# A change to a kernel

A Trainium2 kernel in raw Bass. Each change is traced through the code before it is run; then its result is given, and at the end why.

## The inputs

The reference program's inputs, by name, type and shape:

~~~text
x: float32 [128, 64, 128]
ctx_1024: float32 [128, 64, 128]
L0_attn_Wq: float32 [128, 128]
L0_attn_bq: float32 [128]
L0_attn_Wk: float32 [128, 128]
L0_attn_bk: float32 [128]
L0_attn_Wv: float32 [128, 128]
L0_attn_bv: float32 [128]
L0_ffn_gate_W: float32 [8, 128]
L0_ffn_w1_e: float32 [8, 128, 512]
L0_ffn_w3_e: float32 [8, 128, 512]
L0_ffn_w2_e: float32 [8, 512, 128]
L0_ffn_w1_s: float32 [8, 128, 64]
L0_ffn_w3_s: float32 [8, 128, 64]
L0_ffn_w2_s: float32 [8, 64, 128]
~~~

## The kernel

This version passes the check below. Parts that the changes do not touch are left out, as marked.

~~~python
from contextlib import ExitStack
import concourse.bass as bass
from concourse import mybir
F32 = mybir.dt.float32
F32R = mybir.dt.float32r
BF16 = mybir.dt.bfloat16
I32 = mybir.dt.int32
U32 = mybir.dt.uint32
ACT = mybir.ActivationFunctionType
ALU = mybir.AluOpType
AX = mybir.AxisListType
ds = bass.ds
P = 128
B, S, D = 128, 64, 128
T = B * S
GT = 4
GN = GT * P
# ... lines 18 to 20 left out
E, F, K = 8, 512, 2
FC = F // P
NS, FS = 8, 64
SHARED = E
NB = T * K // P + E
EPS = 1e-5
Q_SCALE = float(D) ** -0.5
X_SCALE = 1.0 / S
ALPHA = 0.5
assert NS * FS == F and 2 * FC == E and NB % 4 == 0 and NG % 2 == 0 and NT <= 256 and 2 * P <= 256 and NB <= 256
class Done:
    def __init__(self, engine, sem, before=0):
        self.engine, self.sem, self.before, self.n = engine, sem, before, 0
# ... lines 34 to 41 left out
class Turns:
    def __init__(self, engine, sem, name, first):
        self.engine, self.sem, self.count = engine, sem, engine.alloc_register(name)
        engine.reg_mov(self.count, first)
    def wait(self, value):
        if isinstance(value, int):
# ... lines 48 to 55 left out
def decoder(nc, x, xT, ctx, ctxT, wqT, bq, wkT, bk, wvT, bv, gwT_in, w1_e, w3_e, w2_e, w1_s, w3_s, w2_s, out):
    stack = ExitStack()
    with stack:
        def sb(name, shape, dt=F32):
            return stack.enter_context(nc.sbuf_tensor(name, shape, dt))
# ... lines 61 to 65 left out
        bank = [*low, kv_bank[:, 0, :], kv_bank[:, 1, :], *high]
# ... lines 67 to 69 left out
        x2_rows = nc.dram_tensor("x2_rows", (T, D), F32, kind="Internal").ap()
        x2T_cols = nc.dram_tensor("x2T_cols", (D, T), F32, kind="Internal").ap()
        y_rows = nc.dram_tensor("y_rows", (T * K + NB * P, D), F32, kind="Internal").ap()
# ... lines 73 to 77 left out
        ident = sb("ident", [P, P])
# ... lines 79 to 81 left out
        src_tab = sb("src_tab", [P, NB], U32)
        dst_tab = sb("dst_tab", [P, NB], U32)
        w_at = sb("w_at", [P, NB], I32)
# ... lines 85 to 90 left out
        iota_blk = sb("iota_blk", [P, NB], BF16)
        first_slot = sb("first_slot", [P, NB])
        unused_row = sb("unused_row", [P, NB])
        pair_code = sb("pair_code", [P, NT * K], I32)
        attention(nc, sem, bank, locals())
        x2_all = sb("x2_all", [P, NT, D])
# ... lines 97 to 99 left out
def attention(nc, sem, bank, m):
# ... lines 101 to 107 left out
    w_hi, w_lo, w2, ident = m["w_hi"], m["w_lo"], m["w2"], m["ident"]
    top_v, top_i, minus_half = m["top_v"], m["top_i"], m["minus_half"]
    stack = ExitStack()
    with stack:
        def sb(name, shape, dt=F32):
            return stack.enter_context(nc.sbuf_tensor(name, shape, dt))
# ... lines 114 to 117 left out
        wT = sb("wT", [P, 3, D])
        gwT = sb("gwT", [P, E])
        bq_two = sb("bq_two", [2, GT * D])
        bq_hi = sb("bq_hi", [2, GT * D], F32R)
        bq_lo = sb("bq_lo", [2, GT * D])
        bq_hl = sb("bq_hl", [P, GT * D], F32R)
# ... lines 124 to 128 left out
        x_res = pair("x_res", [P, GT, D])
        c_in = pair("c_in", [P, GT, D])
# ... lines 131 to 133 left out
        eq = sb("eq", [P, GT, D])
# ... lines 135 to 138 left out
        v = pair("v", [P, GT, D])
        sc_a = sb("sc_a", [P, GT, P])
        sc_x = sb("sc_x", [P, GT, P])
        y1 = sb("y1", [P, GT, D])
        y2 = sb("y2", [P, GT, D])
        x1 = pair("x1_", [P, GT, D])
        x2 = pair("x2_", [P, GT, D])
# ... lines 146 to 164 left out
        y_ok, st_ok, mv_ok, ve_ok, rs_ok, moved_ok, xn_ok = (
            sems(f"{n}1 {n}2") for n in ("y_ok", "st_ok", "mv_ok", "ve_ok", "rs_ok", "moved_ok", "xn_ok"))
# ... lines 167 to 171 left out
        def later(g, n):
            return not isinstance(g, int) or g >= n
        def steps(engine, step, first, stages, split=None):
# ... lines 175 to 195 left out
        def _(sp):
# ... lines 197 to 199 left out
            def step(at):
# ... lines 201 to 205 left out
                if now := at(1):
                    g, gj, gp = now
                    if later(g, 2):
                        sp.wait_ge(y_ok[0], g - 1)
# ... lines 210 to 244 left out
        def _(pool):
            c = Done(pool, consts)
            c.add(nc.gpsimd.memset(ident[:, :], 0.0))
# ... lines 248 to 259 left out
            c.add(nc.gpsimd.affine_select(out=ident[:, :], in_=ident[:, :], compare_op=ALU.not_equal, fill=1.0,
# ... lines 261 to 273 left out
            iota(iota_blk[:, :], [[1, NB]], 0, 0)
            iota(first_slot[:, :], [[P, NB]], 0, 0)
            iota(unused_row[:, :], [[P, NB]], T * K, 1)
# ... lines 277 to 291 left out
            def normalise(n, g, y, to, gp):
                nc.gpsimd.tensor_tensor(to[:, :, :], y[:, :, :], over(mv[n][gp][:, :, 0], D),
# ... lines 294 to 296 left out
                nc.gpsimd.tensor_tensor(to[:, :, :], to[:, :, :], over(rs[n][gp][:, :], D),
                                        ALU.mult).then_inc(xn_ok[n], 1)
            def first_norm(g, gj, gp):
                if later(g, 2):
                    pool.wait_ge(y_ok[1], g - 1)
# ... lines 302 to 321 left out
        def _(pe):
# ... lines 323 to 325 left out
            def transposes(b, of):
                for t in range(GT):
                    last = nc.tensor.transpose(bank[b][:, t * P:(t + 1) * P], of(t), ident[:, :])
# ... lines 329 to 361 left out
            def scores(g, gj, gp):
                pe.wait_ge(kn_ok, g + 1)
                pe.wait_ge(qT_ok, g + 1)
                if later(g, 1):
                    pe.wait_ge(y_ok[0], g)
# ... lines 367 to 371 left out
            def turn_x1(g, gj, gp):
                pe.wait_ge(xn_ok[0], g + 1)
                if later(g, 1):
                    pe.wait_ge(y_ok[1], g)
# ... lines 376 to 424 left out
        def _(act):
            act.dma_start(bq_two[:, :].rearrange("a (j d) -> a j d", j=GT),
                          bq.rearrange("(a b n) -> a b n", a=1, b=1).broadcast_to([2, GT, D])).then_inc(bias_in, 16)
# ... lines 428 to 430 left out
            nc.scalar.activation(bq_hi[:, :], bq_two[:, :], ACT.Copy).then_inc(bhi_ok, 1)
            def split_hi(n):
                act.wait_ge(w_ld[n % 2], 32 * (n // 2 + 1))
                nc.scalar.activation(w_hi[:, n, :, :], w_in[n % 2][:, :, :], ACT.Copy).then_inc(hi_ok, 1)
# ... lines 435 to 458 left out
            def take_qT(g, gj, gp):
# ... lines 460 to 462 left out
                nc.scalar.activation(qT[gp][:, :], bank[0][:, :], ACT.Copy).then_inc(qT_ok, 1)
            def take_v(g, gj, gp):
# ... lines 465 to 467 left out
                nc.scalar.activation(v[gp][:, :, :].rearrange("p t d -> p (t d)"), bank[0][:, :],
                                     ACT.Copy).then_inc(v_ok, 1)
            def take_x1T(g, gj, gp):
# ... lines 471 to 473 left out
                nc.scalar.activation(x1T[:, :], bank[6][:, :], ACT.Copy).then_inc(x1T_ok, 1)
            def cross_block(g, gj, gp):
# ... lines 476 to 478 left out
                for own in (slice(0, S), slice(S, P)):
                    last = nc.scalar.activation(sc_x[own, :, own], tiles(5)[own, :, own], ACT.Copy, scale=X_SCALE)
                last.then_inc(sx_ok, 1)
            def take_x2T(g, gj, gp):
# ... lines 483 to 485 left out
                nc.scalar.activation(x2T[gp][:, :], bank[7][:, :], ACT.Copy).then_inc(x2T_ok, 1)
# ... lines 487 to 506 left out
        def _(dve):
# ... lines 508 to 537 left out
            def add_1(g, gj, gp):
# ... lines 539 to 546 left out
                last.then_inc(y_ok[0], 1)
            def add_2(g, gj, gp):
# ... lines 549 to 551 left out
                nc.vector.tensor_tensor(y2[:, :, :], tiles(6), x1[gp][:, :, :], ALU.add).then_inc(y_ok[1], 1)
            def stats(n, y, g, gj, gp):
                dve.wait_ge(y_ok[n], g + 1)
# ... lines 555 to 633 left out
            nc.vector.tensor_scalar(bq_lo[:, :], bq_lo[:, :], ident[0:2, 1:2], None, ALU.mult).then_inc(blo_ok, 1)
            dve.wait_ge(blo_ok, 2)
            nc.vector.scalar_tensor_tensor(bq_hl[0:2, :], bq_hi[:, :].bitcast(F32), ident[0:2, 0:1], bq_lo[:, :],
# ... lines 637 to 641 left out
def routing(nc, sem, bank, m):
# ... lines 643 to 650 left out
    with stack:
        def sb(name, shape, dt=F32):
            return stack.enter_context(nc.sbuf_tensor(name, shape, dt))
# ... lines 654 to 660 left out
        both = sb("both", [P, NT, E], BF16)
# ... lines 662 to 675 left out
        own = [sb(f"own{n}", [P, NB]) for n in range(2)]
        oh_row = [sb(f"oh_row{n}", [P, P], BF16) for n in range(2 * OC)]
        oh_blk = [sb(f"oh_blk{n}", [P, NB], BF16) for n in range(2 * OC)]
        sg = [sb(f"sg{n}", [P, GN]) for n in range(2)]
        hT = [[sb(f"hT{n}_{c}", [P, GN]) for c in range(FC)] for n in range(2)]
        found = sb("found", [P, NB])
        found_i = sb("found_i", [P, NB], I32)
        place = sb("place", [P, NB])
        moved = sb("moved", [P, NB])
        at_i = sb("at_i", [P, NB], I32)
        at_t = sb("at_t", [P, NB], I32)
        at_p = sb("at_p", [P, NB], I32)
        x2T = sb("r_x2T", [P, GN])
        x_hi = [sb(f"r_x_hi{n}", [P, GN], F32R) for n in range(2)]
        x_lo = [sb(f"r_x_lo{n}", [P, GN], F32R) for n in range(2)]
        x_ld = sem("r_x_ld")
        all_ld = sem("r_all_ld")
        x_hi_ok = sem("r_x_hi_ok")
        x_lo_ok = sem("r_x_lo_ok")
        y_ps = sem("r_y_ps")
# ... lines 696 to 723 left out
        def _(sp):
            def step(g, par, known):
                if later(known, 1):
                    sp.wait_ge(x_lo_ok, g)
# ... lines 728 to 731 left out
        def _(pool):
            def x_low(g, par):
                pool.wait_ge(x_hi_ok, g + 1)
                nc.gpsimd.tensor_tensor(x_lo[par][:, :], x2T[:, :], x_hi[par][:, :].bitcast(F32),
                                        ALU.subtract).then_inc(x_lo_ok, 1)
# ... lines 737 to 744 left out
        def _(pe):
# ... lines 746 to 750 left out
            def up(to, k, c, par):
                w = slice(c * P, (c + 1) * P)
                nc.tensor.matmul(to, w_hi[:, SHARED, k, w], x_hi[par][:, :], start=True, stop=False)
                nc.tensor.matmul(to, w_hi[:, SHARED, k, w], x_lo[par][:, :], start=False, stop=False)
                return nc.tensor.matmul(to, w_lo[:, SHARED, k, w], x_hi[par][:, :], start=False, stop=True)
            def down(g, c, par, known):
# ... lines 757 to 759 left out
                for t in range(GT):
                    last = nc.tensor.matmul(bank[4 + par][:, t * D:(t + 1) * D], hT[par][c][:, t * P:(t + 1) * P],
                                            w2[:, SHARED, c * D:(c + 1) * D],
                                            start=(c == 0 and t == 0), stop=(c == FC - 1),
                                            skip_group_check=True)
                if c == FC - 1:
                    last.then_inc(y_ps, 1)
            def table_of(g, c, known):
                pe.wait_ge(oh_ok, (g - OG0) * FC + c + 1)
                for q in range(OC):
                    at = c % 2 * OC + q
                    last = nc.tensor.matmul(bank[6][:, 0:NB], oh_row[at][:, :], oh_blk[at][:, :],
                                            start=known == OG0 and c == 0 and q == 0, stop=True, skip_group_check=True)
                last.then_inc(oh_used, 1)
            def step(g, par, known):
                for c in range(FC):
                    n = g * FC + c
                    if c == 0:
                        pe.wait_ge(x_lo_ok, g + 1)
# ... lines 779 to 794 left out
        def _(act):
            act.wait_ge(exp_in, 1)
            nc.scalar.activation(e8[:, :, :], e8[:, :, :], ACT.Exp).then_inc(exp_ok, 1)
            def x_high(g, par):
                act.wait_ge(x_ld, 16 * (g + 1))
                nc.scalar.activation(x_hi[par][:, :], x2T[:, :], ACT.Copy).then_inc(x_hi_ok, 1)
            def step(g, par, known):
                for c in range(FC):
# ... lines 803 to 807 left out
                    if c == 1 and (known is None or known + 1 < NG):
                        x_high(g + 1, 1 - par)
            x_high(0, 0)
            groups(act, step)
        @block.vector
        def _(dve):
# ... lines 814 to 862 left out
                last.then_inc(oh_ok, 1)
            def look_back(n):
                if n == 0:
                    dve.wait_ge(oh_used, NK // OC)
                    c_.link(nc.vector.tensor_copy(found[:, :], bank[6][:, 0:NB]))
                    c_.link(nc.vector.tensor_scalar(found_i[:, :], found[:, :].bitcast(I32), 16, None,
                                                    ALU.logical_shift_right))
                    c_.link(nc.vector.tensor_copy(place[:, :], found_i[:, :]))
                if n == 1:
                    c_.link(nc.vector.tensor_scalar(place[:, :], place[:, :], float(-CODE_0), None, ALU.add))
                    c_.add(nc.vector.scalar_tensor_tensor(moved[:, :], place[:, :], 0.0, unused_row[:, :],
                                                          ALU.is_lt, ALU.mult))
                    c_.add(nc.vector.tensor_scalar(at_i[:, :], place[:, :], 0.0, None, ALU.max))
                if n == 2:
                    c_.wait()
                    c_.add(nc.vector.tensor_tensor(dst_tab[:, :], place[:, :], moved[:, :], ALU.max))
                    c_.add(nc.vector.tensor_scalar(at_t[:, :], at_i[:, :], shift + 1, shift,
                                                   ALU.logical_shift_right, ALU.logical_shift_left))
                    c_.add(nc.vector.tensor_scalar(at_p[:, :], at_i[:, :], P - 1, None, ALU.bitwise_and))
                if n == 3:
                    c_.wait()
                    c_.add(nc.vector.tensor_tensor(src_tab[:, :], at_t[:, :], at_p[:, :], ALU.add))
            def add_shared(g, par):
                dve.wait_ge(all_ld, 16 * (g + 1))
                dve.wait_ge(y_ps, g + 1)
                at = x2_all[:, ds(g * GT, GT), :].rearrange("p t d -> p (t d)")
                nc.vector.scalar_tensor_tensor(at, bank[4 + par][:, :], ALPHA / NS, at, ALU.mult,
                                               ALU.add).then_inc(added, 1)
            def aside(n):
                if n == 0:
                    dve.wait_ge(exp_ok, 1)
                    c_.add(nc.vector.reduce_sum(den[:, :], e8[:, :, :], AX.X))
                if n == 1:
                    c_.wait()
                    c_.add(nc.vector.reciprocal(rden[:, :], den[:, :]))
                    c_.add(nc.vector.memset(own[0][:, :], 0.0))
                if n == 2:
                    c_.wait()
                    for k in range(K):
                        c_.add(nc.vector.scalar_tensor_tensor(gates[:, k, :], rden[:, :], 1.0 - ALPHA, e8[:, :, k],
                                                              ALU.mult, ALU.mult))
                if n >= 1:
                    e = n - 1
                    c_.wait()
                    c_.add(nc.vector.scalar_tensor_tensor(own[(e + 1) % 2][:, :], first_slot[:, :], end[:, e:e + 1],
                                                          own[e % 2][:, :], ALU.is_ge, ALU.add))
            def step(g, par, known):
                for c in range(FC):
                    n = g * FC + c
                    if paired(known):
                        one_hots(g, c, known)
                    dve.wait_ge(sg_ok, n + 1)
                    dve.wait_ge(u_ps, n + 1)
                    if c == 0 and later(known, 2):
                        dve.wait_ge(y_ps, g - 1)
                    nc.vector.tensor_tensor(hT[par][c][:, :], sg[c % 2][:, :], bank[2 + c % 2][:, :],
                                            ALU.mult).then_inc(hT_ok, 1)
                    if known is not None and known < 2:
                        place_of(known * FC + c)
                    if c == 1 and later(known, 2):
                        add_shared(g - 2, par)
                    if known is not None and known == OG1:
                        look_back(c)
                    if known is not None and known >= NG - 2:
                        aside((known - NG + 2) * FC + c)
            groups(dve, step)
            c_.wait()
            c_.add(nc.vector.tensor_scalar(w_at[:, :], own[(E - 1) % 2][:, :], float(F), None, ALU.mult))
            for g in range(NG - 2, NG):
                add_shared(g, g % 2)
def experts(nc, sem, bank, m):
    w_hi, w_lo, w2, ident = m["w_hi"], m["w_lo"], m["w2"], m["ident"]
    src_tab, dst_tab, w_at = m["src_tab"], m["dst_tab"], m["w_at"]
    x2_rows, y_rows = m["x2_rows"], m["y_rows"]
    stack = ExitStack()
    with stack:
        def sb(name, shape, dt=F32):
            return stack.enter_context(nc.sbuf_tensor(name, shape, dt))
        R = 4
        src = [sb(f"src{n}", [P, 1], U32) for n in range(R)]
# ... lines 943 to 950 stand in the diff
        src_ok = sem("e_src_ok")
        gathered = [sem(f"e_gathered{n}") for n in range(R)]
        scattered = [sem(f"e_scattered{n}") for n in range(R)]
        xT_ps = sem("e_xT_ps")
        x_hi_ok = sem("e_x_hi_ok")
        x_lo_ok = sem("e_x_lo_ok")
        g_ps = sem("e_g_ps")
        u_ps = sem("e_u_ps")
        sg_ok = sem("e_sg_ok")
        h_ok = sem("e_h_ok")
        hT_ps = sem("e_hT_ps")
# ... lines 962 to 967 stand in the diff
                step(b, b // R, b % R)
            with engine.Fori(2, NB // R - 2) as j:
                for r in range(R):
                    step(j * R + r, j, r, inner=True)
            for b in range(NB - 2 * R, NB + 3):
                step(b, b // R, b % R)
        @block.gpsimd
        def _(pool):
            src_turn = Turns(pool, src_ok, "n_src", 2 * R + 5 + 1)
            y_turn = Turns(pool, y_ok, "n_y", 2 * R - 3 + 1)
            def gather(b, r):
                src_turn.wait(b + 1)
                nc.gpsimd.indirect_dma_start(xg[r][:, :], None, x2_rows,
                                             bass.IndirectOffsetOnAxis(src[r][:, 0:1], 0)
                                             ).then_inc(gathered[r], 16)
            def scatter(b, r):
                y_turn.wait(b + 1)
                nc.gpsimd.indirect_dma_start(y_rows, bass.IndirectOffsetOnAxis(dst[r][:, 0:1], 0),
                                             y[r][:, :], None).then_inc(scattered[r], 16)
            for b in range(5):
                gather(b, b % R)
            def step(b, j, r, inner=False):
                if inner or b >= 3:
                    scatter(b - 3, (r - 3) % R)
                if inner or b + 5 < NB:
                    gather(b + 5, (r + 5) % R)
            steps(pool, step)
            for n in range(R):
                pool.wait_ge(scattered[n], 16 * (NB // R))
        @block.tensor
        def _(pe):
            at_reg = [pe.alloc_register(f"w_at{n}") for n in range(2)]
            w2_at_reg = [pe.alloc_register(f"w2_at{n}") for n in range(2)]
            def look_up(b, par):
                pe.reg_load(at_reg[par], w_at[0:1, ds(b, 1)])
            def weights_at(regs, par):
                return pe.snap(regs[par], min_val=0, max_val=(E - 1) * F)
            def product(to, x, at):
                def columns(w):
                    return w[:, :, :, :].rearrange("p e k f -> p (e k f)")[:, ds(at, F)]
                nc.tensor.matmul(to, x[0], columns(w_hi), start=True, stop=False)
# ... lines 1009 to 1035 stand in the diff
                    pe.wait_ge(h_ok, b)
                    for c in range(FC):
                        last = nc.tensor.transpose(bank[4 + other][:, c * P:(c + 1) * P],
                                                   h[other][:, c * P:(c + 1) * P], ident[:, :])
                    last.then_inc(hT_ps, 1)
# ... lines 1041 to 1050 stand in the diff
                if inner or b < NB:
                    pe.reg_mov(w2_at_reg[par], at_reg[par])
# ... lines 1053 to 1072 stand in the diff
            steps(act, step)
        @block.vector
# ... lines 1075 to 1083 stand in the diff
            take_x(0, 0)
            stage(R, 0)
            take_x(1, 1)
            def step(b, j, r, inner=False):
# ... lines 1088 to 1105 stand in the diff
def combine(nc, sem, bank, m):
    x2_all, gates, minus_half, y_rows, out_rows = m["x2_all"], m["gates"], m["minus_half"], m["y_rows"], m["out_rows"]
    group_rows = m["group_rows"]
    stack = ExitStack()
    with stack:
        def sb(name, shape, dt=F32):
            return stack.enter_context(nc.sbuf_tensor(name, shape, dt))
        def pair(name, shape):
            return [sb(f"{name}{n}", shape) for n in range(2)]
        R = 4
        def ring(name, shape):
            return [sb(f"{name}{n}", shape) for n in range(R)]
        yk = ring("yk", [P, GT, K, D])
        z = ring("z", [P, GT, D])
        mv = ring("f_mv", [P, GT, 2])
        ve = ring("f_ve", [P, GT])
        rs = ring("f_rs", [P, GT])
        shift = ring("f_shift", [P, GT])
        first = pair("first", [P, GT, D])
        part = pair("part", [P, GT, D])
        st = pair("f_st", [P, GT, 6])
        res = pair("res", [P, GT, D])
        y_ld = [sem(f"f_y_ld{n}") for n in range(R)]
        stored = [sem(f"f_stored{n}") for n in range(2)]
        first_ok, part_ok, z_ok, st_ok, mv_ok, ve_ok, rs_ok, shift_ok, res_ok = (
            sem(f"f_{n}") for n in "first_ok part_ok z_ok st_ok mv_ok ve_ok rs_ok shift_ok res_ok".split())
        block = stack.enter_context(nc.Block())
        def groups(engine, step):
            for g in range(R):
                step(g, 0, g)
            with engine.Fori(1, NG // R) as j:
                for r in range(R):
                    step(j * R + r, j, r)
        def later(g, n):
            return not isinstance(g, int) or g >= n
        @block.sync
        def _(sp):
            def load(g, r):
                sp.dma_start(yk[r][:, :, :, :].rearrange("p t k d -> p (t k) d"),
                             y_rows[ds(g * GN * K, GN * K), :].rearrange("(n p) d -> p n d", p=P)
                             ).then_inc(y_ld[r], 16)
            def store(g, par):
                sp.wait_ge(res_ok, g + 1)
                sp.dma_start(group_rows(out_rows, g), res[par][:, :, :]).then_inc(stored[par], 16)
            LAG = R + 2
            for g in range(R):
                load(g, g)
            for g in range(R, 2 * R):
                sp.wait_ge(part_ok, g - R + 1)
                load(g, g % R)
                if g >= LAG:
                    store(g - LAG, (g - LAG) % 2)
            with sp.Fori(2, NG // R) as j:
                for r in range(R):
                    g = j * R + r
                    sp.wait_ge(part_ok, g - R + 1)
                    load(g, r)
                    store(g - LAG, (r - LAG) % 2)
            for g in range(NG - LAG, NG):
                store(g, g % 2)
            for n in range(2):
                sp.wait_ge(stored[n], 16 * (NG // 2))
        @block.scalar
        def _(act):
            def normalise(g, r):
                act.wait_ge(shift_ok, g + 1)
                if later(g, 2):
                    act.wait_ge(stored[r % 2], stores_before(g, r))
                for t in range(GT):
                    last = nc.scalar.activation(res[r % 2][:, t, :], z[r][:, t, :], ACT.Identity,
                                                bias=shift[r][:, t:t + 1], scale=rs[r][:, t:t + 1])
                last.then_inc(res_ok, 1)
            def stores_before(g, r):
                return 16 * (g // 2) if isinstance(g, int) else 8 * (g - r % 2)
            def step(g, j, r):
                act.wait_ge(y_ld[r], 16 * (j + 1))
                if later(g, 2):
                    act.wait_ge(part_ok, g - 1)
                for t in range(GT):
                    last = nc.scalar.activation(first[r % 2][:, t, :], yk[r][:, t, 0, :], ACT.Copy,
# ... lines 1186 to 1249 left out
def kernel(**inputs):
# ... lines 1251 to 1256 left out
    def laid_out(name):
        if name in _TOKENS_LAST:
            return inputs[_TOKENS_LAST[name]].reshape(T, D).T
# ... lines 1260 to 1264 left out
    out = nc.dram_tensor("out_0_dram", (B, S, D), _mybir.dt.float32, kind="ExternalOutput").ap()
# ... lines 1266 to 1268 left out
~~~

## The check

Each version is built for the chip and then run in the instruction-level simulator with its race detector on. The run must end, and the outputs must be finite and agree with the reference within bounds. A version can fail by a data race, a semaphore race, a deadlock, NaN or inf, wrong values, a read of memory that it has not written, or a refusal by the build. The simulator fills memory that was never written with NaN and refuses most reads of bytes that still belong to an earlier tile. The race detector takes semaphore waits and drains, with what follows from them, as order. Queue order serves between TensorE's matmuls and transposes, except in the row-tile case below; on another engine it does not order a compute instruction's write after an earlier compute instruction's read, whatever the distance. It also counts as data races, when nothing orders them, two engines on one PSUM bank and 32-partition quadrant, reads included; two matmuls from different row tiles of one tiling mode into one bank and quadrant; and two Pool instructions in which different Q7 cores both read or both write the same 16 partitions, the cores being counted from each operand's start partition. A wait on an engine's compute instruction covers its earlier compute instructions. Most reads of SBUF or PSUM bytes last written under another tensor's name are refused, padding included.

## Change 1, to the kernel above

~~~diff
--- before.py
+++ after.py
@@ -943,8 +943,8 @@
         dst = [sb(f"dst{n}", [P, 1], U32) for n in range(R)]
         xg = [sb(f"xg{n}", [P, D]) for n in range(R)]
         y = [sb(f"e_y{n}", [P, D]) for n in range(R)]
-        x_hi = [sb(f"e_x_hi{n}", [P, P], F32R) for n in range(2)]
-        x_lo = [sb(f"e_x_lo{n}", [P, P], F32R) for n in range(2)]
+        x_hi = [sb(f"e_x_hi{n}", [P, P], F32R) for n in range(R)]
+        x_lo = [sb(f"e_x_lo{n}", [P, P], F32R) for n in range(R)]
         sg = [sb(f"e_sg{n}", [P, F]) for n in range(2)]
         h = [sb(f"e_h{n}", [P, F]) for n in range(2)]
         hT = [sb(f"e_hT{n}", [P, F]) for n in range(2)]
@@ -962,6 +962,10 @@
         hT_ok = sem("e_hT_ok")
         y_ps = sem("e_y_ps")
         y_ok = sem("e_y_ok")
+        def x_cols(r):
+            return bank[6 + (r + 1) % 2][:, 0:P]
+        def y_cols(r):
+            return bank[6 + r % 2][:, P:P + D]
         block = stack.enter_context(nc.Block())
         def steps(engine, step):
             for b in range(2 * R):
@@ -1009,27 +1013,29 @@
                 nc.tensor.matmul(to, x[1], columns(w_hi), start=False, stop=False)
                 return nc.tensor.matmul(to, x[0], columns(w_lo), start=False, stop=True)
             def transpose_x(b, j, r):
-                if not isinstance(b, int) or b >= 1:
-                    pe.wait_ge(x_lo_ok, b)
+                if not isinstance(b, int) or b >= 2:
+                    pe.wait_ge(x_lo_ok, b - 1)
+                if not isinstance(b, int) or b >= 7:
+                    pe.wait_ge(y_ok, b - 6)
                 pe.wait_ge(gathered[r], 16 * (j + 1))
-                nc.tensor.transpose(bank[7][:, 0:P], xg[r][:, :], ident[:, :]).then_inc(xT_ps, 1)
+                nc.tensor.transpose(x_cols(r), xg[r][:, :], ident[:, :]).then_inc(xT_ps, 1)
             look_up(0, 0)
-            for b in range(2):
+            for b in range(3):
                 transpose_x(b, 0, b)
             def step(b, j, r, inner=False):
                 par, other = r % 2, 1 - r % 2
                 if inner or b < NB:
                     at = weights_at(at_reg, par)
                     pe.wait_ge(x_lo_ok, b + 1)
-                    x = (x_hi[par][:, :], x_lo[par][:, :])
+                    x = (x_hi[r][:, :], x_lo[r][:, :])
                     if inner or b >= 2:
                         pe.wait_ge(sg_ok, b - 1)
                     product(bank[par][:, :], x, at * 2).then_inc(g_ps, 1)
                     if inner or b >= 2:
                         pe.wait_ge(h_ok, b - 1)
                     product(bank[2 + par][:, :], x, at * 2 + F).then_inc(u_ps, 1)
-                if inner or b + 2 < NB:
-                    transpose_x(b + 2, j + (r + 2) // R, (r + 2) % R)
+                if inner or b + 3 < NB:
+                    transpose_x(b + 3, j + (r + 3) // R, (r + 3) % R)
                 if inner or b + 1 < NB:
                     look_up(b + 1, other)
                 if inner or 1 <= b <= NB:
@@ -1041,10 +1047,11 @@
                 if inner or 2 <= b <= NB + 1:
                     before = weights_at(w2_at_reg, par)
                     pe.wait_ge(hT_ok, b - 1)
-                    if inner or b >= 3:
-                        pe.wait_ge(y_ok, b - 2)
+                    if inner or b + 3 >= NB and b >= 4:
+                        pe.wait_ge(x_lo_ok, min(b + 2, NB))
+                        pe.wait_ge(y_ok, b - 3)
                     for c in range(FC):
-                        last = nc.tensor.matmul(bank[6][:, 0:D], hT[par][:, c * P:(c + 1) * P],
+                        last = nc.tensor.matmul(y_cols(par), hT[par][:, c * P:(c + 1) * P],
                                                 w2[:, :, :].rearrange("p e f -> p (e f)")[:, ds(before + c * D, D)],
                                                 start=(c == 0), stop=(c == FC - 1))
                     last.then_inc(y_ps, 1)
@@ -1053,20 +1060,22 @@
             steps(pe, step)
         @block.scalar
         def _(act):
-            def x_high(b, par):
+            def x_high(b, r):
                 act.wait_ge(xT_ps, b + 1)
-                nc.scalar.activation(x_hi[par][:, :], bank[7][:, 0:P], ACT.Copy).then_inc(x_hi_ok, 1)
+                if not isinstance(b, int) or b >= 5:
+                    act.wait_ge(y_ps, b - 4)
+                nc.scalar.activation(x_hi[r][:, :], x_cols(r), ACT.Copy).then_inc(x_hi_ok, 1)
             for b in range(2):
                 x_high(b, b)
             def step(b, j, r, inner=False):
                 par, other = r % 2, 1 - r % 2
+                if inner or b + 2 < NB:
+                    x_high(b + 2, (r + 2) % R)
                 if inner or b < NB:
                     act.wait_ge(g_ps, b + 1)
                     if inner or b >= 2:
                         act.wait_ge(h_ok, b - 1)
                     nc.scalar.activation(sg[par][:, :], bank[par][:, :], ACT.Silu).then_inc(sg_ok, 1)
-                if inner or b + 2 < NB:
-                    x_high(b + 2, par)
                 if inner or 1 <= b <= NB:
                     act.wait_ge(hT_ps, b)
                     nc.scalar.activation(hT[other][:, :], bank[4 + other][:, :], ACT.Copy).then_inc(hT_ok, 1)
@@ -1075,9 +1084,9 @@
         def _(dve):
             def stage(b, r):
                 nc.vector.tensor_copy(src[r][:, :], src_tab[:, ds(b, 1)]).then_inc(src_ok, 1)
-            def take_x(b, par):
+            def take_x(b, r):
                 dve.wait_ge(x_hi_ok, b + 1)
-                nc.vector.tensor_tensor(x_lo[par][:, :], bank[7][:, 0:P], x_hi[par][:, :].bitcast(F32),
+                nc.vector.tensor_tensor(x_lo[r][:, :], x_cols(r), x_hi[r][:, :].bitcast(F32),
                                         ALU.subtract).then_inc(x_lo_ok, 1)
             for b in range(R):
                 stage(b, b)
@@ -1088,18 +1097,20 @@
                 par, other = r % 2, 1 - r % 2
                 if inner or b >= 3:
                     dve.wait_ge(y_ps, b - 2)
+                    if inner or b + 2 < NB:
+                        dve.wait_ge(x_hi_ok, b + 3)
                     at = (r - 3) % R
                     if inner or b >= 3 + R:
                         dve.wait_ge(scattered[at], 16 * (j - 1 + r // 3))
                     nc.vector.tensor_copy(dst[at][:, :], dst_tab[:, ds(b - 3, 1)])
-                    nc.vector.tensor_copy(y[at][:, :], bank[6][:, 0:D]).then_inc(y_ok, 1)
+                    nc.vector.tensor_copy(y[at][:, :], y_cols(at)).then_inc(y_ok, 1)
                 if inner or b < NB:
                     dve.wait_ge(sg_ok, b + 1)
                     dve.wait_ge(u_ps, b + 1)
                     nc.vector.tensor_tensor(h[par][:, :], sg[par][:, :], bank[2 + par][:, :],
                                             ALU.mult).then_inc(h_ok, 1)
                 if inner or b + 2 < NB:
-                    take_x(b + 2, par)
+                    take_x(b + 2, (r + 2) % R)
                 if inner or b + 5 < NB:
                     stage(b + 5, (r + 1) % R)
             steps(dve, step)
~~~

### Trace

1. Hunks in order.
- `x_hi` and `x_lo` grow from 2 to R=4 buffers.
- `x_cols(r)` is columns 0:128 of bank 7 (r even) or 6 (r odd). `y_cols(r)` is columns 128:256 of bank 6 (r even) or 7 (r odd).
- PE `transpose_x` waits on `x_lo_ok` b-1 and `y_ok` b-6, with three transposes ahead instead of two.
- The down product targets `y_cols(par)`, with `x_lo_ok` and `y_ok` waits in the loop and the tail.
- ACT `x_high` gains a `y_ps` wait and moves ahead of Silu.
- DVE `take_x` indexes by r, and the y copy waits on `x_hi_ok` b+3.

2. Space and operands. Four extra [128,128] 4-byte buffers add 2048 bytes per partition. Columns 0:256 of fp32 are 1 KiB of a 2 KiB bank, and banks 6 and 7 are used whole elsewhere. TensorE writes PSUM, while ACT and DVE read it with one PSUM operand each. These are legal.

3. Start of PE. Transpose 0 goes to bank 7, transpose 1 to bank 6. Transpose 2 returns to bank 7 behind `pe.wait_ge(x_lo_ok, b - 1)`, which is 1. That increment is `take_x(0)`, which itself waits for `x_high(0)`, so both readers of x(0) are done.

4. Can transpose b+3 overwrite or collide with anything in step b? For b even it goes to bank 6. The previous x there is x(b+1), and the wait is `x_lo_ok` >= b+2, which is `take_x(b+1)`. The last y there is y(b-4), and the wait is `y_ok` >= b-3, exactly that copy. The `b >= 7` guard starts at step 4, where y(0) is the first one needed. For b=20: transpose 23, bank 6, `x_lo_ok` 22, `y_ok` 17 (y(16)). The counts fit.

5. In the same step PE then writes y(b-2), also into bank 6 for b even, beside the fresh x(b+3). Could ACT read x(b+3) during that matmul? The Trainium skill's PSUM page makes a PE write against an ACT read of one bank and quadrant a collision even at disjoint columns. `act.wait_ge(y_ps, b - 4)` for x_high(b+3) asks for b-1, which is y(b-2) completed. Transposes 3 and 4 precede any y, and x_high(5) is the first with the wait (`y_ps` >= 1), matching y(0) in step 2. `take_x` follows `x_hi_ok`, so it is covered as well.

6. The chain for y starts with `start=(c == 0)` and clears written bits over the whole bank. The PSUM page says that only bits are cleared, so x(b+3) keeps its data. No x transpose lies between the four matmuls of a y chain, and the h transposes use banks 4 and 5. The sums are unharmed.

7. DVE step b copies y(b-3), bank 7 for b even. ACT may be reading x(b+2) there. The added `dve.wait_ge(x_hi_ok, b + 3)` orders that read first. The next PE write there is transpose b+4 in step b+1, waiting for `y_ok` b-2, this copy, and `x_lo_ok` b+3, the later `take_x(b+2)`. Bank 7 has no unordered pair.

8. ACT against older DVE reads: x_high(b+2) follows transpose b+2, which waited for `take_x(b)` and the copy of y(b-4-1), `y_ok` b-4. The other bank serves `take_x(b+1)` and y(b-4). That closes the ACT–DVE pair.

9. Reuse of the four-deep buffers. x_high(b+2) rewrites the slot of x(b-2). `xT_ps` b+3 comes from PE step b-1, after product(b-2) of step b-2, and a wait covers earlier instructions of that engine. Transpose b+2 also waited for `x_lo_ok` b+1, past take_x(b-2). `x_lo` is rewritten after `x_hi_ok` b+3 and inherits the same order. First reuse: x_high(4) needs transpose 4 in step 1, after product(0).

10. Gather reuse. gather(b+5) refills the slot of transpose(b+1). `stage(b+5)` comes after `take_x(b+2)`, and therefore after `xT_ps` b+3. The gather waits for that stage through `src_turn`. Its source index slot is covered because transpose(b+1) waited for `gathered`. Transpose b+3 needs a gather issued in Pool step b-2, so the longer lead is fed.

11. Deadlock by the new order? ACT step b first needs y(b-3) from PE step b-1. That y needs `hT_ok` b-2 from ACT step b-2 and, in the loop, `y_ok` b-4 and `x_lo_ok` b+1 from DVE step b-2. Transpose b+2 needs the same DVE step. DVE step b needs x_high(b+2), which is now ahead of Silu(b). PE step b needs only DVE step b-1 at these points. In step 2 ACT reads x(4), with no y wait. No cycle appears.

12. Tail, NB even. At b=NB-3 no transpose is left, and y(NB-5) goes to bank 7, last holding x(NB-2). `x_lo_ok` NB-1 covers that, and `y_ok` NB-6 covers y(NB-7). At b=NB-2, y(NB-4) goes to bank 6 with `x_lo_ok` NB, covering x(NB-1). Later steps keep NB, the total of increments.

13. Inside Fori, `min(b + 2, NB)` receives a register expression. NB is 8192*2/128+8=136, so j runs 2..31, b ends at 127, and b+2 reaches at most 129. The intended value is therefore b+2, and that wait merely repeats step 4's. How an expression compares with an integer is not shown. If the comparison chose NB, PE would wait for 136 at b=8 and hang, and if comparison were refused the build would stop. The printed lines do not settle this, so it remains the doubt.

14. Parities: PE in step b uses r for block b-2, and DVE uses `at`=(r-3)%4 for block b-3. Both give the block's parity, so the copy reads the bank that was written.

15. Weighing. No race, stale read or cycle was found. The riskiest access is ACT's read of x(b+3) beside the y(b-2) matmul in one bank, closed by `act.wait_ge(y_ps, b - 4)`. The remaining risk is `min` over a loop expression, which could turn into a hang or a build error. The forecast is a pass.

Verdict before the run: it passes the check (chance of passing: 66 in 100).

### Result

The version passed the check. It also gave the right result on a Trainium2 chip.

## Why change 1 passed

A near version failed with a data race:

~~~text
PsumBankConflict: PSUM bank conflict (core 0): PE WRITE(bank7) and the earlier DVE READ(bank7) both use PSUM bank 7, partitions 0-31, and nothing orders them: the earlier instruction is DVE instruction #1720 and engine PE is only synchronized with DVE instructions through #1719.
Prior Instruction I-6412 : DVE TensorTensor wait:S[e_x_hi_ok]>=135 out=[dt.float32r@e_x_lo2_set:[[128, 128], [1, 128]]] in=[dt.float32@bank7_set:[[512, 128], [1, 128]], dt.float32@e_x_hi2_set:[[128, 128], [1, 128]]] op=AluOpType.subtract  update:S[e_x_lo_ok]++1
[cut]
~~~

From that version to this one:

~~~diff
--- before.py
+++ after.py
@@ -1049,4 +1049,5 @@
                     pe.wait_ge(hT_ok, b - 1)
                     if inner or b + 3 >= NB and b >= 4:
+                        pe.wait_ge(x_lo_ok, min(b + 2, NB))
                         pe.wait_ge(y_ok, b - 3)
                     for c in range(FC):
~~~

The tightest place is the tail, where `transpose_x` stops. At `b=133` (`NB=136`) PE writes y(131) through `y_cols(1)`, bank 7 columns 128:256, while x(134) sits in columns 0:128 of that bank.

In the loop, `transpose_x(b + 3, ...)` runs before the down product and waits for `x_lo_ok` b+2. At 133 there is no block 136 to transpose, so the added `pe.wait_ge(x_lo_ok, min(b + 2, NB))` asks for 135, which is `take_x(134)`.

The near version lacks only that line. Its message names the read: `S[e_x_hi_ok]>=135`, `e_x_lo2`, `bank7`, which is `take_x(134)` in DVE step 132. The PE write is likely y(131). The remaining waits stop earlier: `pe.wait_ge(y_ok, b - 3)` is 130, the copy of y(129), and `pe.wait_ge(h_ok, b)` is 133, the product h(132). In DVE step 132 that product stands directly before `take_x(134)`, which fits "synchronized with DVE instructions through #1719" against #1720.

The deciding rule is in the message, the check and the PSUM skill page alike: two engines on one bank and quadrant need an order. The page adds that disjoint columns collide too.

The trace in hindsight. The forecast was right. Step 12 decided it: at b=NB-3 no transpose is left, y(NB-5) enters the bank of x(NB-2), and `x_lo_ok` NB-1 covers that. The near version's message confirms that pair. Step 13 left a guess open, `min` over a loop expression; the build and the run settle that it neither hangs nor is refused, though how it is evaluated is still not shown. Its claim that the wait "merely repeats step 4's" inside the loop holds. Step 15 ranked the ACT read closed by `act.wait_ge(y_ps, b - 4)` as riskiest. The run shows only the tail wait to be indispensable; removing the ACT wait is not run.

To carry over. When two kinds of data share a PSUM bank and a wait inside one producer also orders the other producer's write, check the tail steps where the first producer no longer runs, and find the line that restates its wait there.
